# Splitting the x high-part copy into two halves and reordering the opening and tail schedules of tiles, key-max products and the last PV product

A Trainium2 kernel in raw Bass, reviewed for correctness before it was run.

## The reference

~~~python
import numpy as np
import jax
import jax.numpy as jnp
def _softmax(x, axis=-1):
    return jax.nn.softmax(x, axis=axis)
def _gelu(x):
    return jax.nn.gelu(x, approximate=True)
def _silu(x):
    return jax.nn.silu(x)
def _sigmoid(x):
    return jax.nn.sigmoid(x)
def _layernorm(x, axis=-1, eps=1e-5):
    m = jnp.mean(x, axis=axis, keepdims=True)
    v = jnp.var(x, axis=axis, keepdims=True)
    return (x - m) / jnp.sqrt(v + eps)
def _scatter_add(tgt, idx, src, axis=0):
    return tgt.at[idx].add(src)
def _segment_sum(src, seg, n):
    return jax.ops.segment_sum(src, seg, n)
kernel_name = 'mk_conv_seq_d1_conv_nchw192_8aa788'
def setup_inputs(seed: int = 0):
    np.random.seed(seed)
    _w = jnp.asarray
    def _rec_inputs():
        import jax
        import jax.numpy as jnp
        _gk = jax.random.key(seed)
        x = -0.0001538 + 1 * jax.random.normal(jax.random.fold_in(_gk, 1), (8, 192, 64, 64), jnp.float32)
        return x
    x = _rec_inputs()
    def _L0_conv_setup():
        import jax, jax.numpy as jnp
        import numpy as np
        LATENT = 96
        RDK = LATENT ** 0.5
        key = jax.random.key(seed)
        k1, k2, k3, k4, k5 = jax.random.split(key, 5)
        B, C, H, W = (8, 192, 64, 64)
        x = jax.random.normal(k1, (B, C, H, W), dtype=jnp.float32)
        Wt = jax.random.normal(k2, (3 * LATENT, C), dtype=jnp.float32) * 0.05
        bt = jax.random.normal(k3, (3 * LATENT,), dtype=jnp.float32) * 0.05
        Wd = jax.random.normal(k4, (C, LATENT), dtype=jnp.float32) * 0.05
        bd = jax.random.normal(k5, (C,), dtype=jnp.float32) * 0.05
        return {'x': x, 'Wt': Wt, 'bt': bt, 'Wd': Wd, 'bd': bd}
    _L0_conv_all = _L0_conv_setup()
    _L0_conv_in = {k: v for k, v in _L0_conv_all.items() if k in ('Wt', 'bt', 'Wd', 'bd', )}
    del _L0_conv_all
    return {
        "x": x,
        "L0_conv_Wt": _L0_conv_in["Wt"],
        "L0_conv_bt": _L0_conv_in["bt"],
        "L0_conv_Wd": _L0_conv_in["Wd"],
        "L0_conv_bd": _L0_conv_in["bd"],
    }
def reference(x, L0_conv_Wt, L0_conv_bt, L0_conv_Wd, L0_conv_bd):
    import jax
    import jax.numpy as jnp
    def _L0_conv_ref(x, Wt, bt, Wd, bd):
        import jax, jax.numpy as jnp
        import numpy as np
        LATENT = 96
        RDK = LATENT ** 0.5
        B, C, H, W = x.shape
        N = H * W
        t = jnp.einsum('bchw,oc->bohw', x, Wt) + bt[None, :, None, None]
        Q = t[:, :LATENT]
        V = t[:, LATENT:2 * LATENT]
        K = t[:, 2 * LATENT:]
        Qf = Q.reshape(B, LATENT, N)
        Vf = V.reshape(B, LATENT, N)
        Kf = K.reshape(B, LATENT, N)
        score = jnp.einsum('bcq,bck->bqk', Qf, Kf) / jnp.asarray(RDK, x.dtype)
        index = jax.nn.softmax(score, axis=1)
        out = jnp.einsum('bcq,bqk->bck', Vf, index).reshape(B, LATENT, H, W)
        out = jnp.einsum('bchw,oc->bohw', out, Wd) + bd[None, :, None, None]
        return out + x
    def _gn(v, G=32, eps=1e-5):
        B_, C_, H_, W_ = v.shape
        g = v.reshape(B_, G, C_ // G, H_, W_)
        m = jnp.mean(g, axis=(2, 3, 4), keepdims=True)
        s = jnp.var(g, axis=(2, 3, 4), keepdims=True)
        return ((g - m) / jnp.sqrt(s + eps)).reshape(v.shape)
    def _ln_c(v, eps=1e-6):
        m = jnp.mean(v, axis=1, keepdims=True)
        s = jnp.var(v, axis=1, keepdims=True)
        return (v - m) / jnp.sqrt(s + eps)
    def _ln_t(v, eps=1e-5):
        m = jnp.mean(v, axis=-1, keepdims=True)
        s = jnp.var(v, axis=-1, keepdims=True)
        return (v - m) / jnp.sqrt(s + eps)
    def _to_tokens(v):
        B_, C_, H_, W_ = v.shape
        return v.reshape(B_, C_, H_ * W_).transpose(0, 2, 1)
    def _from_tokens(t, like):
        B_, C_, H_, W_ = like.shape
        return t.transpose(0, 2, 1).reshape(B_, C_, H_, W_)
    x = _L0_conv_ref(x, L0_conv_Wt, L0_conv_bt, L0_conv_Wd, L0_conv_bd)
    return x
_drawn_inputs = setup_inputs
def setup_inputs(seed=0):
    import zlib
    import numpy as np
    out = dict(_drawn_inputs(seed))
    spreads = {}
    factors = {'L0_conv_Wt': 4.226}
    for name, (base, spread) in spreads.items():
        noise = np.random.default_rng([zlib.crc32(name.encode()), seed]).standard_normal(out[name].shape)
        drawn = base * np.exp(spread * noise) if base else spread * noise
        out[name] = jnp.asarray(drawn.astype(out[name].dtype))
    for name, factor in factors.items():
        out[name] = (out[name] * factor).astype(out[name].dtype)
    return out
~~~

## The kernel before

This version passed the check below.

~~~python
from contextlib import ExitStack
import concourse.bass as bass
from concourse import mybir
F32 = mybir.dt.float32
F32R = mybir.dt.float32r
ALU = mybir.AluOpType
ACT = mybir.ActivationFunctionType
AX = mybir.AxisListType
def attention_conv_kernel(nc, x, wt, bt, wd, out):
    B, C, N = x.shape
    L = wd.shape[0] - 1
    W3 = 3 * L
    P = 128
    R = C - P
    HALVES = 2
    CH = C // HALVES
    CHUNK = 512
    CHUNKS = N // CHUNK
    QT = N // P
    KT = CHUNK // P
    QB = N // CHUNK
    MAXES = KT * QB
    VG = 4
    MADE = 3 * QB
    SCALE = float(L) ** -0.5
    RING = 4
    LAG = 2
    STAGES = 4
    XRING = 4
    INVERT_SLOT = 6
    PROJECT_SLOT = [16, 19]
    MAX_IN_SLOT = [[n for n in range(MAXES) if 1 + n * 26 // MAXES == t] for t in range(QT)]
    LAST_PROJECT_SLOT = [17, 19]
    LAST_MAX_IN_SLOT = [[t - 6] if t >= 6 else [] for t in range(QT)]
    TILES = [(kind, i) for i in range(QB - 1) for kind in "kqv"]
    TILES = TILES[:-1] + [("q", QB - 1), ("k", QB - 1), ("v", QB - 2), ("v", QB - 1)]
    TILE_SLOTS = {("k", 0): 3}
    for i in range(QB - 1):
        TILE_SLOTS.setdefault(("k", i), 4 * i + {4: 4, 5: 3}.get(i, 2))
        TILE_SLOTS["q", i] = 4 * i + (5 if i == 4 else 4)
        TILE_SLOTS["v", i] = 4 * i + (6 if i in (3, 4) else 5)
    del TILE_SLOTS["v", QB - 2]
    TILE_IN_SLOT = {t: TILES.index(tile) for tile, t in TILE_SLOTS.items()}
    SPLIT_IN_SLOT = {max(0, 4 * i - 2): i for i in range(QB)}
    IN_SLOTS = len(TILE_IN_SLOT)
    Q_LAST = TILES.index(("q", QB - 1))
    TILE_BANK = []
    for u in range(len(TILES)):
        TILE_BANK.append(0 if u == 0 or TILES[u] == ("v", 3) else 1 - TILE_BANK[-1])
    BEFORE_PROJECT = TILES.index(("k", 3))
    AFTER_PROJECT = TILES.index(("k", 4))
    def tile_before(u):
        return max([w + 1 for w in range(u) if TILE_BANK[w] == TILE_BANK[u]], default=0)
    def tiles_of(i):
        return max(u for u, (_, w) in enumerate(TILES) if w == i) + 1
    def last_q(n):
        return TILES.index(("q", n // KT)) + 1
    FIRST_LEFT = QT - 6
    TAIL = [("tile", IN_SLOTS), ("pv", QT - 2), ("max", FIRST_LEFT), ("max", FIRST_LEFT + 1), ("pv", QT - 1),
            ("max", MAXES - 4), ("max", MAXES - 3), ("tile", IN_SLOTS + 1), ("max", MAXES - 2), ("max", MAXES - 1),
            ("tile", IN_SLOTS + 2), ("tile", IN_SLOTS + 3)]
    START = []
    for u, (kind, i) in enumerate(TILES[:IN_SLOTS - 2]):
        START.append(("tile", u))
        if kind == "v":
            START += [("max", n) for n in range(KT * i, KT * i + KT)]
    START += [("tile", IN_SLOTS - 2), ("tile", IN_SLOTS - 1)] + [("max", n) for n in range(KT * (QB - 2), FIRST_LEFT)]
    START += [e for e in TAIL if e[0] != "pv"]
    y_view = out.rearrange("b (h c) n -> b c h n", h=HALVES)
    x_view = x.rearrange("b (h c) n -> b c h n", h=HALVES)
    ctx = ExitStack()
    with ctx:
        def sb(name, shape, dt=F32):
            return ctx.enter_context(nc.sbuf_tensor(name, shape, dt))
        def bank(name):
            return ctx.enter_context(nc.psum_tensor(name, [P, CHUNK], F32))
        def sem(name):
            return ctx.enter_context(nc.semaphore(name))
        x_stage = sb("x_stage", [P, STAGES, 2, CHUNK])
        x_hi = sb("x_hi", [P, XRING, 2, CHUNK], F32R)
        x_lo = sb("x_lo", [P, XRING, 2, CHUNK], F32R)
        wa_in = sb("wa_in", [P, W3])
        wa_hi = sb("wa_hi", [P, W3], F32R)
        wa_lo = sb("wa_lo", [P, W3], F32R)
        wb_mix = sb("wb_mix", [P, W3], F32R)
        wb_bias = sb("wb_bias", [R + 2, W3], F32R)
        bias_lo = sb("bias_lo", [R + 2, W3], F32R)
        wd_hi = sb("wd_hi", [L + 1, C], F32R)
        wd_lo = sb("wd_lo", [L + 1, C], F32R)
        q_hi = sb("q_hi", [L + 1, N], F32R)
        q_lo = sb("q_lo", [L, N], F32R)
        k_hi = sb("k_hi", [L + 1, N], F32R)
        k_lo = sb("k_lo", [L, N], F32R)
        v_hi = sb("v_hi", [P, QT, L + 2], F32R)
        v_lo = sb("v_lo", [P, QT, L + 2], F32R)
        k_max = sb("k_max", [L, KT, P], F32R)
        part_max = sb("part_max", [P, KT, QB])
        neg_max = sb("neg_max", [P, KT], F32R)
        p_hi = sb("p_hi", [P, RING, CHUNK], F32R)
        p_lo = sb("p_lo", [P, RING, CHUNK], F32R)
        acc_sb = sb("acc_sb", [L + 1, CHUNK])
        sums = sb("sums", [P, KT])
        inverse = sb("inverse", [P, KT])
        inverse_row = sb("inverse_row", [1, CHUNK])
        inverse_all = sb("inverse_all", [P, CHUNK])
        att = sb("att", [L + 1, CHUNK])
        att_hi = sb("att_hi", [L + 1, CHUNK], F32R)
        att_lo = sb("att_lo", [L + 1, CHUNK], F32R)
        x_res = sb("x_res", [CH, HALVES, CHUNK])
        y_sb = sb("y_sb", [CH, HALVES, CHUNK])
        wb_in = x_stage[:, STAGES - 2, 1, 0:W3]
        bias_in = x_stage[R:R + 2, STAGES - 1, 0, 0:W3]
        wd_in = x_stage[0:L + 1, STAGES - 1, 1, 0:C]
        s_bank = [bank(f"s_bank{i}") for i in range(RING)]
        m_bank = [bank(f"m_bank{i}") for i in range(2)]
        y_bank = bank("y_bank")
        acc_bank = bank("acc_bank")
        tile_banks = [s_bank[RING - 1], y_bank]
        def s_of(t, making):
            return s_bank[t % (RING - 1 if making else RING)][:, :]
        weights_in = sem("weights_in")
        w_hi_done = sem("w_hi_done")
        w_lo_done = sem("w_lo_done")
        bias_moved = sem("bias_moved")
        ones_set = sem("ones_set")
        x_in = [sem(f"x_in{i}") for i in range(STAGES)]
        x_hi_done = sem("x_hi_done")
        x_lo_done = sem("x_lo_done")
        made = sem("made")
        hi_done = sem("hi_done")
        lo_done = sem("lo_done")
        k_copied = sem("k_copied")
        max_made = sem("max_made")
        max_taken = sem("max_taken")
        neg_max_done = sem("neg_max_done")
        max_row_in = sem("max_row_in")
        s_made = sem("s_made")
        p_hi_done = sem("p_hi_done")
        p_done = sem("p_done")
        p_lo_done = sem("p_lo_done")
        pv_done = sem("pv_done")
        acc_out = sem("acc_out")
        sums_in = sem("sums_in")
        inverse_done = sem("inverse_done")
        inverse_row_in = sem("inverse_row_in")
        inverse_spread = sem("inverse_spread")
        att_done = sem("att_done")
        y_made = sem("y_made")
        x_res_in = sem("x_res_in")
        y_done = sem("y_done")
        y_out = sem("y_out")
        def cols(j):
            return bass.ds(j * CHUNK, CHUNK)
        def is_zero(v):
            return isinstance(v, int) and v == 0
        def walk(eng, start, chunk):
            start()
            chunk(0, 0, 0, first=True)
            with eng.Fori(0, B - 1) as b:
                c = b * CHUNKS
                with eng.Fori(1, CHUNKS - 1) as j:
                    chunk(c + j, b, j)
                chunk(c + CHUNKS - 1, b, CHUNKS - 1, making=True)
                chunk(c + CHUNKS, b + 1, 0, first=True)
            c = (B - 1) * CHUNKS
            with eng.Fori(1, CHUNKS - 1) as j:
                chunk(c + j, B - 1, j)
            chunk(c + CHUNKS - 1, B - 1, CHUNKS - 1, final=True)
        def load_x(eng, b, j):
            stage = j % STAGES
            for dst, c0, c1, part in ((slice(0, R), P, C, 1), (slice(R, P), P, C, 1), (slice(0, P), 0, P, 0)):
                eng.dma_start(x_stage[dst, stage, part, :], x[b, c0:c1, cols(j)]).then_inc(x_in[stage], 16)
        block = ctx.enter_context(nc.Block())
        @block.sync
        def _(sp):
            def y_stored(c):
                sp.wait_ge(y_out, 16 * (c + 1))
            def move_max_row(c, j, stored=None):
                sp.wait_ge(neg_max_done, c + 1)
                if stored is not None:
                    y_stored(stored)
                row = k_hi[L:L + 1, cols(j)].rearrange("o (p t) -> o p t", t=KT)
                sp.dma_start(row.bitcast(F32), neg_max[:, :].bitcast(F32)).then_inc(max_row_in, 16)
            def finish(c, b, j):
                sp.dma_start(x_res[:, :, :], x_view[b, :, :, cols(j)]).then_inc(x_res_in, 16)
                sp.wait_ge(acc_out, c + 1)
                sp.dma_start(sums[:, :], acc_sb[0:1, :].rearrange("o (p t) -> o p t", t=KT)).then_inc(sums_in, 16)
                sp.wait_ge(inverse_done, c + 1)
                sp.dma_start(inverse_row[0:1, :].rearrange("o (p t) -> o p t", t=KT), inverse[:, :])\
                    .then_inc(inverse_row_in, 16)
                sp.wait_ge(inverse_row_in, 16 * (c + 1))
                sp.dma_start(inverse_all[:, :], inverse_row[0:1, None, :].to_broadcast([1, P, CHUNK]))\
                    .then_inc(inverse_spread, 16)
                sp.wait_ge(y_done, HALVES * (c + 1))
                sp.dma_start(y_view[b, :, :, cols(j)], y_sb[:, :, :]).then_inc(y_out, 16)
            def start():
                move_max_row(0, 0)
            def chunk(c, b, j, first=False, making=False, final=False):
                if making:
                    sp.wait_ge(made, MADE * (b + 1))
                    for i in range(2):
                        load_x(sp, b + 1, i)
                if not first:
                    finish(c - 1, b, j - 1)
                elif not is_zero(c):
                    finish(c - 1, b - 1, CHUNKS - 1)
                if final:
                    y_stored(c - 1)
                else:
                    move_max_row(c + 1, 0 if making else j + 1, None if is_zero(c) else c - 1)
            for src, dst in ((wt[0:P, :], wa_in[:, :]), (wt[P:C, :], wb_in[0:R, :]), (wt[P:C, :], wb_in[R:P, :]),
                             (bt.to_broadcast([2, W3]), bias_in), (wd, wd_in)):
                sp.dma_start(dst, src).then_inc(weights_in, 16)
            for j in range(2):
                load_x(sp, 0, j)
            sp.wait_ge(w_lo_done, 4)
            sp.dma_start(wb_bias[R + 1:R + 2, :].bitcast(F32), bias_lo[R:R + 1, :].bitcast(F32)).then_inc(bias_moved, 16)
            walk(sp, start, chunk)
            finish(B * CHUNKS - 1, B - 1, CHUNKS - 1)
            y_stored(B * CHUNKS - 1)
        @block.gpsimd
        def _(pool):
            def split_x(b, j):
                pool.wait_ge(x_hi_done, QB * b + j + 1)
                for part, rows in ((0, P), (1, R)):
                    nc.gpsimd.tensor_tensor(x_lo[0:rows, j % XRING, part, :], x_stage[0:rows, j % STAGES, part, :],
                                            x_hi[0:rows, j % XRING, part, :], ALU.subtract).then_inc(x_lo_done, 1)
            def finish(c):
                pool.wait_ge(inverse_spread, 16 * (c + 1))
                for dst in (att, att_hi):
                    nc.gpsimd.tensor_tensor(dst[:, :], acc_sb[:, :], inverse_all[0:L + 1, :], ALU.mult)\
                        .then_inc(att_done, 1)
                pool.wait_ge(att_done, 3 * c + 2)
                nc.gpsimd.tensor_tensor(att_lo[:, :], att[:, :], att_hi[:, :], ALU.subtract).then_inc(att_done, 1)
            def start():
                for j in range(QB):
                    split_x(0, j)
            def chunk(c, b, j, first=False, making=False, final=False):
                if making:
                    for i in range(3):
                        split_x(b + 1, i)
                if not is_zero(c):
                    finish(c - 1)
                if making:
                    for i in range(3, QB):
                        split_x(b + 1, i)
            nc.gpsimd.memset(v_hi[:, :, 0:1].bitcast(F32), 1.0).then_inc(ones_set, 1)
            nc.gpsimd.memset(v_lo[:, :, 0:1].bitcast(F32), 0.0).then_inc(ones_set, 1)
            walk(pool, start, chunk)
            finish(B * CHUNKS - 1)
        @block.tensor
        def _(pe):
            def max_product(c, n):
                if n == 0:
                    pe.wait_ge(k_copied, c + 1)
                if n >= 2:
                    pe.wait_ge(max_taken, MAXES * c + n - 1)
                kt, qb = n % KT, n // KT
                nc.tensor.matmul(m_bank[n % 2][:, :], k_max[:, kt, :], q_hi[0:L, qb * CHUNK:(qb + 1) * CHUNK],
                                 start=True, stop=True).then_inc(max_made, 1)
            def max_product_made(b, n):
                if n % KT == 0:
                    pe.wait_ge(hi_done, MADE * b + last_q(n))
                max_product(CHUNKS * b, n)
            def make_tile(b, u, c=None):
                kind, i = TILES[u]
                if tile_before(u):
                    pe.wait_ge(lo_done, MADE * b + tile_before(u))
                if u == AFTER_PROJECT and c is not None:
                    pe.wait_ge(y_done, HALVES * c)
                pe.wait_ge(x_lo_done, 2 * (QB * b + i + 1))
                r = i % XRING
                dst = tile_banks[TILE_BANK[u]]
                if kind == "v":
                    s = slice(L, 2 * L)
                    for t in range(VG):
                        q = slice(t * P, (t + 1) * P)
                        o = dst[:, t * L:(t + 1) * L]
                        nc.tensor.matmul(o, x_stage[:, i % STAGES, 0, q], wa_in[:, s], start=True, stop=False)
                        nc.tensor.matmul(o, x_hi[:, r, 1, q], wb_mix[:, s], start=False, stop=False)
                        last = nc.tensor.matmul(o, x_lo[0:R + 2, r, 1, q], wb_bias[:, s], start=False, stop=True)
                else:
                    s = slice(0, L) if kind == "q" else slice(2 * L, 3 * L)
                    o = dst[0:L, :]
                    nc.tensor.matmul(o, wa_hi[:, s], x_hi[:, r, 0, :], start=True, stop=False)
                    nc.tensor.matmul(o, wa_lo[:, s], x_hi[:, r, 0, :], start=False, stop=False)
                    nc.tensor.matmul(o, wa_hi[:, s], x_lo[:, r, 0, :], start=False, stop=False)
                    nc.tensor.matmul(o, wb_mix[:, s], x_hi[:, r, 1, :], start=False, stop=False)
                    last = nc.tensor.matmul(o, wb_bias[:, s], x_lo[0:R + 2, r, 1, :], start=False, stop=True)
                last.then_inc(made, 1)
            def start():
                for what, n in START:
                    if what == "tile":
                        make_tile(0, n)
                    else:
                        max_product_made(0, n)
            def add_pv(c, t):
                pe.wait_ge(p_lo_done, QT * c + t + 1)
                for i, (v, p) in enumerate(((v_hi, p_hi), (v_lo, p_hi), (v_hi, p_lo))):
                    last = nc.tensor.matmul(acc_bank[0:L + 1, :], v[:, t, 0:L + 1], p[:, t % RING, :],
                                            start=(t == 0 and i == 0), stop=(t == QT - 1 and i == 2))
                last.then_inc(pv_done, 1)
            def project(c, h):
                if h == 0:
                    pe.wait_ge(att_done, 3 * (c + 1))
                else:
                    pe.wait_ge(y_done, HALVES * c + h)
                s = slice(h * CH, (h + 1) * CH)
                nc.tensor.matmul(y_bank[0:CH, :], wd_hi[:, s], att_hi[:, :], start=True, stop=False)
                nc.tensor.matmul(y_bank[0:CH, :], wd_lo[:, s], att_hi[:, :], start=False, stop=False)
                nc.tensor.matmul(y_bank[0:CH, :], wd_hi[:, s], att_lo[:, :], start=False, stop=True)\
                    .then_inc(y_made, 1)
            def chunk(c, b, j, first=False, making=False, final=False):
                pe.wait_ge(max_row_in, 16 * (c + 1))
                if first:
                    pe.wait_ge(lo_done, MADE * b + Q_LAST + 1)
                projects = LAST_PROJECT_SLOT if making else PROJECT_SLOT
                for t in range(QT):
                    if first and t == RING - 1:
                        pe.wait_ge(lo_done, MADE * (b + 1))
                    q = slice(t * P, (t + 1) * P)
                    dst = s_of(t, making)
                    nc.tensor.matmul(dst, q_hi[:, q], k_hi[:, cols(j)], start=True, stop=False)
                    nc.tensor.matmul(dst, q_hi[0:L, q], k_lo[:, cols(j)], start=False, stop=False)
                    nc.tensor.matmul(dst, q_lo[:, q], k_hi[0:L, cols(j)], start=False, stop=True).then_inc(s_made, 1)
                    if not making and not final:
                        for n in MAX_IN_SLOT[t]:
                            max_product(c + 1, n)
                    if t in projects and not is_zero(c):
                        if making and t == projects[0]:
                            pe.wait_ge(lo_done, MADE * (b + 1) + BEFORE_PROJECT + 1)
                        project(c - 1, projects.index(t))
                    if t == LAG and not is_zero(c):
                        pe.wait_ge(acc_out, c)
                    if t >= LAG:
                        add_pv(c, t - LAG)
                    elif t == 0 and not first:
                        for w in range(QT - LAG, QT):
                            add_pv(c - 1, w)
                    if making:
                        for n in LAST_MAX_IN_SLOT[t]:
                            max_product_made(b + 1, n)
                        if t in TILE_IN_SLOT:
                            make_tile(b + 1, TILE_IN_SLOT[t], c)
                if making:
                    for what, n in TAIL:
                        if what == "tile":
                            make_tile(b + 1, n)
                        elif what == "pv":
                            add_pv(c, n)
                        else:
                            max_product_made(b + 1, n)
                elif final:
                    for t in range(QT - LAG, QT):
                        add_pv(c, t)
            pe.wait_ge(w_lo_done, 4)
            pe.wait_ge(w_hi_done, 4)
            pe.wait_ge(bias_moved, 16)
            pe.wait_ge(ones_set, 4)
            walk(pe, start, chunk)
            for h in range(HALVES):
                project(B * CHUNKS - 1, h)
        @block.scalar
        def _(act):
            def split_x(b, j):
                if j >= XRING:
                    act.wait_ge(made, MADE * b + tiles_of(j - XRING))
                if 1 <= j < QB - 1:
                    if j + 1 >= STAGES:
                        act.wait_ge(made, MADE * b + tiles_of(j + 1 - STAGES))
                        act.wait_ge(x_lo_done, 2 * (QB * b + j + 2 - STAGES))
                    elif is_zero(b):
                        act.wait_ge(w_lo_done, 4)
                    load_x(act, b, j + 1)
                act.wait_ge(x_in[j % STAGES], 48 * (QB // STAGES * b + j // STAGES + 1))
                nc.scalar.activation(x_hi[:, j % XRING, :, :], x_stage[:, j % STAGES, :, :], ACT.Copy)\
                    .then_inc(x_hi_done, 1)
            def copy_k(c, j):
                src = k_hi[0:L, cols(j)].rearrange("l (p t) -> l t p", t=KT)
                nc.scalar.activation(k_max[:, :, :], src, ACT.Copy).then_inc(k_copied, 1)
            def store_acc(c):
                act.wait_ge(pv_done, QT * (c + 1))
                nc.scalar.activation(acc_sb[:, :], acc_bank[0:L + 1, :], ACT.Copy).then_inc(acc_out, 1)
            def tile_hi(b, u):
                kind, i = TILES[u]
                act.wait_ge(made, MADE * b + u + 1)
                src = tile_banks[TILE_BANK[u]]
                if kind == "v":
                    nc.scalar.activation(v_hi[:, i * VG:(i + 1) * VG, 1:L + 1],
                                         src[:, 0:VG * L].rearrange("p (t l) -> p t l", t=VG), ACT.Copy)\
                        .then_inc(hi_done, 1)
                else:
                    dst = q_hi if kind == "q" else k_hi
                    nc.scalar.activation(dst[0:L, i * CHUNK:(i + 1) * CHUNK], src[0:L, :], ACT.Copy)\
                        .then_inc(hi_done, 1)
                if u == 0:
                    act.wait_ge(hi_done, MADE * b + 1)
                    copy_k(b * CHUNKS, 0)
            def start():
                split_x(0, 0)
                for u, (kind, i) in enumerate(TILES):
                    if kind == "k" and i < QB - 1:
                        split_x(0, i + 1)
                    tile_hi(0, u)
            def chunk(c, b, j, first=False, making=False, final=False):
                if not making and not final:
                    act.wait_ge(hi_done, MADE * (b + 1))
                    act.wait_ge(max_made, MAXES * (c + 1))
                    copy_k(c + 1, j + 1)
                for t in range(QT):
                    s = s_of(t, making)
                    act.wait_ge(s_made, QT * c + t + 1)
                    if t >= RING or not first:
                        act.wait_ge(pv_done, QT * c + t - RING + 1)
                    nc.scalar.activation(p_hi[:, t % RING, :], s, ACT.Exp, scale=SCALE).then_inc(p_hi_done, 1)
                    nc.scalar.activation(s, s, ACT.Exp, scale=SCALE).then_inc(p_done, 1)
                    if t == 0 and not first:
                        store_acc(c - 1)
                    if making:
                        if t in SPLIT_IN_SLOT:
                            split_x(b + 1, SPLIT_IN_SLOT[t])
                        if t in TILE_IN_SLOT:
                            tile_hi(b + 1, TILE_IN_SLOT[t])
                if making:
                    for what, n in TAIL:
                        if what == "tile":
                            tile_hi(b + 1, n)
                        elif what == "pv" and n == QT - 1:
                            store_acc(c)
                elif final:
                    store_acc(c)
            act.wait_ge(weights_in, 80)
            nc.scalar.activation(wa_hi[:, :], wa_in[:, :], ACT.Copy).then_inc(w_hi_done, 1)
            nc.scalar.activation(wb_mix[:, :], wb_in, ACT.Copy).then_inc(w_hi_done, 1)
            nc.scalar.activation(wb_bias[0:R, :], wb_in[0:R, :], ACT.Copy)
            nc.scalar.activation(wb_bias[R:R + 2, :], bias_in, ACT.Copy).then_inc(w_hi_done, 1)
            nc.scalar.activation(wd_hi[:, :], wd_in, ACT.Copy).then_inc(w_hi_done, 1)
            walk(act, start, chunk)
        @block.vector
        def _(dve):
            def take_max(c, n):
                dve.wait_ge(max_made, MAXES * c + n + 1)
                kt, qb = n % KT, n // KT
                nc.vector.tensor_reduce(part_max[:, kt, qb:qb + 1], m_bank[n % 2][:, :], axis=AX.X, op=ALU.max)\
                    .then_inc(max_taken, 1)
                if n == MAXES - 1:
                    dve.wait_ge(max_taken, MAXES * (c + 1))
                    if not is_zero(c):
                        dve.wait_ge(max_row_in, 16 * c)
                    nc.vector.tensor_reduce(neg_max[:, :], part_max[:, :, :], axis=AX.X, op=ALU.max, negate=True)\
                        .then_inc(neg_max_done, 1)
            def tile_lo(b, u):
                kind, i = TILES[u]
                dve.wait_ge(hi_done, MADE * b + u + 1)
                src = tile_banks[TILE_BANK[u]]
                if kind == "v":
                    at = (slice(None), slice(i * VG, (i + 1) * VG), slice(1, L + 1))
                    nc.vector.tensor_tensor(v_lo[at], src[:, 0:VG * L].rearrange("p (t l) -> p t l", t=VG),
                                            v_hi[at], ALU.subtract).then_inc(lo_done, 1)
                else:
                    hi, lo = (q_hi, q_lo) if kind == "q" else (k_hi, k_lo)
                    at = (slice(0, L), slice(i * CHUNK, (i + 1) * CHUNK))
                    nc.vector.tensor_tensor(lo[at], src[0:L, :], hi[at], ALU.subtract).then_inc(lo_done, 1)
            def start():
                for what, n in START:
                    if what == "tile":
                        tile_lo(0, n)
                    elif what == "max":
                        take_max(0, n)
            def invert(c):
                dve.wait_ge(sums_in, 16 * (c + 1))
                nc.vector.reciprocal(inverse[:, :], sums[:, :]).then_inc(inverse_done, 1)
            def add_x(c, h):
                if h == 0:
                    dve.wait_ge(x_res_in, 16 * (c + 1))
                dve.wait_ge(y_made, HALVES * c + h + 1)
                nc.vector.tensor_tensor(y_sb[:, h, :], y_bank[0:CH, :], x_res[:, h, :], ALU.add).then_inc(y_done, 1)
            def chunk(c, b, j, first=False, making=False, final=False):
                projects = LAST_PROJECT_SLOT if making else PROJECT_SLOT
                for t in range(QT):
                    if making:
                        for n in LAST_MAX_IN_SLOT[t]:
                            take_max(c + 1, n)
                    elif not final:
                        for n in MAX_IN_SLOT[t]:
                            take_max(c + 1, n)
                    dve.wait_ge(p_done, QT * c + t + 1)
                    nc.vector.tensor_tensor(p_lo[:, t % RING, :], s_of(t, making), p_hi[:, t % RING, :],
                                            ALU.subtract).then_inc(p_lo_done, 1)
                    if not is_zero(c):
                        if t == INVERT_SLOT:
                            invert(c - 1)
                        if t in projects:
                            add_x(c - 1, projects.index(t))
                    if making and t in TILE_IN_SLOT:
                        tile_lo(b + 1, TILE_IN_SLOT[t])
                if making:
                    tile_lo(b + 1, IN_SLOTS)
                    for n in range(FIRST_LEFT, MAXES):
                        take_max(c + 1, n)
                    for u in range(IN_SLOTS + 1, MADE):
                        tile_lo(b + 1, u)
            nc.vector.memset(x_lo[R:R + 2, :, 1, :].bitcast(F32), 1.0).then_inc(ones_set, 1)
            nc.vector.memset(q_hi[L:L + 1, :].bitcast(F32), 1.0).then_inc(ones_set, 1)
            dve.wait_ge(w_hi_done, 4)
            nc.vector.tensor_tensor(wa_lo[:, :], wa_in[:, :], wa_hi[:, :], ALU.subtract).then_inc(w_lo_done, 1)
            nc.vector.tensor_tensor(wb_mix[R:P, :], wb_in[R:P, :], wb_mix[R:P, :], ALU.subtract).then_inc(w_lo_done, 1)
            nc.vector.tensor_tensor(bias_lo[R:R + 2, :], bias_in, wb_bias[R:R + 2, :], ALU.subtract)\
                .then_inc(w_lo_done, 1)
            nc.vector.tensor_tensor(wd_lo[:, :], wd_in, wd_hi[:, :], ALU.subtract).then_inc(w_lo_done, 1)
            walk(dve, start, chunk)
            invert(B * CHUNKS - 1)
            for h in range(HALVES):
                add_x(B * CHUNKS - 1, h)
def kernel(x, L0_conv_Wt, L0_conv_bt, L0_conv_Wd, L0_conv_bd):
    import numpy as np
    import concourse.bacc as bacc
    from concourse.bass_utils import run_bass_kernel_spmd
    x = np.asarray(x)
    w, bt, wd, bd = (np.asarray(a) for a in (L0_conv_Wt, L0_conv_bt, L0_conv_Wd, L0_conv_bd))
    B, C, H, W = x.shape
    arrays = {
        "x_dram": np.ascontiguousarray(x.reshape(B, C, H * W)),
        "wt_dram": np.ascontiguousarray(w.T),
        "bt_dram": np.ascontiguousarray(bt[None]),
        "wd_dram": np.ascontiguousarray(np.concatenate([bd[None], wd.T])),
    }
    nc = bacc.Bacc("TRN2", target_bir_lowering=False, num_devices=1)
    args = [nc.dram_tensor(n, a.shape, mybir.dt.from_np(a.dtype), kind="ExternalInput").ap() for n, a in arrays.items()]
    out = nc.dram_tensor("out_dram", arrays["x_dram"].shape, mybir.dt.from_np(x.dtype), kind="ExternalOutput").ap()
    attention_conv_kernel(nc, *args, out)
    r = run_bass_kernel_spmd(nc, [arrays], core_ids=[0])
    return r.results[0]["out_dram"].reshape(B, C, H, W)
~~~

## The change

The rounding copy of each x chunk on the Scalar engine is cut into two instructions, one per channel part. GpSimd can then start on the first part's remainder earlier, and the Scalar engine's work spreads over two adjacent slots. In the opening, key-max products are issued in pairs after the V and K tiles. The Vector engine takes each pair's maxima before the remainder of the tile just made, so it does not wait for the Scalar engine. In the batch tail, the last PV product moves behind the max products so the next batch's row maximum is ready sooner.

~~~diff
--- before.py
+++ after.py
@@ -40,9 +40,9 @@
         TILE_SLOTS["q", i] = 4 * i + (5 if i == 4 else 4)
         TILE_SLOTS["v", i] = 4 * i + (6 if i in (3, 4) else 5)
     del TILE_SLOTS["v", QB - 2]
     TILE_IN_SLOT = {t: TILES.index(tile) for tile, t in TILE_SLOTS.items()}
-    SPLIT_IN_SLOT = {max(0, 4 * i - 2): i for i in range(QB)}
+    SPLIT_IN_SLOT = {max(0, 4 * i - 2) + part: (i, part) for i in range(QB) for part in range(2)}
     IN_SLOTS = len(TILE_IN_SLOT)
     Q_LAST = TILES.index(("q", QB - 1))
     TILE_BANK = []
     for u in range(len(TILES)):
@@ -55,18 +55,27 @@
         return max(u for u, (_, w) in enumerate(TILES) if w == i) + 1
     def last_q(n):
         return TILES.index(("q", n // KT)) + 1
     FIRST_LEFT = QT - 6
-    TAIL = [("tile", IN_SLOTS), ("pv", QT - 2), ("max", FIRST_LEFT), ("max", FIRST_LEFT + 1), ("pv", QT - 1),
+    TAIL = [("tile", IN_SLOTS), ("pv", QT - 2), ("max", FIRST_LEFT), ("max", FIRST_LEFT + 1),
             ("max", MAXES - 4), ("max", MAXES - 3), ("tile", IN_SLOTS + 1), ("max", MAXES - 2), ("max", MAXES - 1),
-            ("tile", IN_SLOTS + 2), ("tile", IN_SLOTS + 3)]
+            ("pv", QT - 1), ("tile", IN_SLOTS + 2), ("tile", IN_SLOTS + 3)]
     START = []
-    for u, (kind, i) in enumerate(TILES[:IN_SLOTS - 2]):
+    for u, (kind, i) in enumerate(TILES[:IN_SLOTS]):
         START.append(("tile", u))
-        if kind == "v":
-            START += [("max", n) for n in range(KT * i, KT * i + KT)]
-    START += [("tile", IN_SLOTS - 2), ("tile", IN_SLOTS - 1)] + [("max", n) for n in range(KT * (QB - 2), FIRST_LEFT)]
+        if u > 1 and kind != "q":
+            START += [("max", n) for n in (range(KT * i, KT * i + 2) if kind == "v" else range(KT * i - 2, KT * i))]
+    START += [("max", n) for n in range(KT * (QB - 2), FIRST_LEFT)]
     START += [e for e in TAIL if e[0] != "pv"]
+    START_DVE = []
+    for e in START:
+        if e[0] == "max" and START_DVE and START_DVE[-1][0] == "tile":
+            held = START_DVE.pop()
+            START_DVE += [e, held]
+        elif e[0] == "max" and len(START_DVE) > 1 and START_DVE[-2][0] == "max":
+            START_DVE.insert(-1, e)
+        else:
+            START_DVE.append(e)
     y_view = out.rearrange("b (h c) n -> b c h n", h=HALVES)
     x_view = x.rearrange("b (h c) n -> b c h n", h=HALVES)
     ctx = ExitStack()
     with ctx:
@@ -220,10 +229,10 @@
             y_stored(B * CHUNKS - 1)
         @block.gpsimd
         def _(pool):
             def split_x(b, j):
-                pool.wait_ge(x_hi_done, QB * b + j + 1)
                 for part, rows in ((0, P), (1, R)):
+                    pool.wait_ge(x_hi_done, 2 * (QB * b + j) + part + 1)
                     nc.gpsimd.tensor_tensor(x_lo[0:rows, j % XRING, part, :], x_stage[0:rows, j % STAGES, part, :],
                                             x_hi[0:rows, j % XRING, part, :], ALU.subtract).then_inc(x_lo_done, 1)
             def finish(c):
                 pool.wait_ge(inverse_spread, 16 * (c + 1))
@@ -361,9 +370,14 @@
             for h in range(HALVES):
                 project(B * CHUNKS - 1, h)
         @block.scalar
         def _(act):
-            def split_x(b, j):
+            def split_x(b, j, part):
+                if part == 0:
+                    load_next(b, j)
+                nc.scalar.activation(x_hi[:, j % XRING, part, :], x_stage[:, j % STAGES, part, :], ACT.Copy)\
+                    .then_inc(x_hi_done, 1)
+            def load_next(b, j):
                 if j >= XRING:
                     act.wait_ge(made, MADE * b + tiles_of(j - XRING))
                 if 1 <= j < QB - 1:
                     if j + 1 >= STAGES:
@@ -372,10 +386,8 @@
                     elif is_zero(b):
                         act.wait_ge(w_lo_done, 4)
                     load_x(act, b, j + 1)
                 act.wait_ge(x_in[j % STAGES], 48 * (QB // STAGES * b + j // STAGES + 1))
-                nc.scalar.activation(x_hi[:, j % XRING, :, :], x_stage[:, j % STAGES, :, :], ACT.Copy)\
-                    .then_inc(x_hi_done, 1)
             def copy_k(c, j):
                 src = k_hi[0:L, cols(j)].rearrange("l (p t) -> l t p", t=KT)
                 nc.scalar.activation(k_max[:, :, :], src, ACT.Copy).then_inc(k_copied, 1)
             def store_acc(c):
@@ -396,12 +408,14 @@
                 if u == 0:
                     act.wait_ge(hi_done, MADE * b + 1)
                     copy_k(b * CHUNKS, 0)
             def start():
-                split_x(0, 0)
+                for part in range(2):
+                    split_x(0, 0, part)
                 for u, (kind, i) in enumerate(TILES):
                     if kind == "k" and i < QB - 1:
-                        split_x(0, i + 1)
+                        for part in range(2):
+                            split_x(0, i + 1, part)
                     tile_hi(0, u)
             def chunk(c, b, j, first=False, making=False, final=False):
                 if not making and not final:
                     act.wait_ge(hi_done, MADE * (b + 1))
@@ -417,9 +431,9 @@
                     if t == 0 and not first:
                         store_acc(c - 1)
                     if making:
                         if t in SPLIT_IN_SLOT:
-                            split_x(b + 1, SPLIT_IN_SLOT[t])
+                            split_x(b + 1, *SPLIT_IN_SLOT[t])
                         if t in TILE_IN_SLOT:
                             tile_hi(b + 1, TILE_IN_SLOT[t])
                 if making:
                     for what, n in TAIL:
@@ -461,9 +475,9 @@
                     hi, lo = (q_hi, q_lo) if kind == "q" else (k_hi, k_lo)
                     at = (slice(0, L), slice(i * CHUNK, (i + 1) * CHUNK))
                     nc.vector.tensor_tensor(lo[at], src[0:L, :], hi[at], ALU.subtract).then_inc(lo_done, 1)
             def start():
-                for what, n in START:
+                for what, n in START_DVE:
                     if what == "tile":
                         tile_lo(0, n)
                     elif what == "max":
                         take_max(0, n)
~~~

## The check

The check is the build for the chip, then a run in the instruction-level simulator with its race detector on. The run must end, and the outputs must be finite and agree with the reference within bounds. The ways it can end:

A. it passes
B. a data race: two accesses to the same memory (SBUF, PSUM or DRAM) that nothing orders, a PSUM bank conflict among them
C. a semaphore race: a wait that different increments can meet, or an increment or clear that is not ordered with a wait and can change what the wait sees
D. deadlock or hang: instructions wait on each other for ever, whether the build finds the cycle, the simulator stops, or the run times out
E. NaN or inf turns up in an output or on the way
F. wrong values: finite, but they differ from the reference by more than the check allows
G. a read of memory that was never written or still holds another tile's data, or an access out of bounds
H. the build refuses the kernel: no space, an operand or instruction that the hardware rules do not allow, or a check of the builder such as low-precision accumulation
I. the chip stops the program with an error

## The review, before the run

Constants used: QB=8, KT=4, MADE=24, MAXES=32, QT=32, IN_SLOTS=20, FIRST_LEFT=26. TILES runs k0 q0 v0 … k6 q6 (0 to 19), then q7, k7, v6, v7 (20 to 23).

**Opening order, deadlock.** This is the riskiest area, because PE and DVE now walk different lists.
- PE runs t0 t1 t2 m0 m1 t3 m2 m3 t4 t5 m4 m5 t6 m6 m7 and so on. It ends t18 m22 m23 t19 m24 m25 t20 m26–m29 t21 m30 m31 t22 t23.
- The indices run 0 to 31 without gap: `v` gives 4i and 4i+1, the next `k` gives 4i+2 and 4i+3.
- In START_DVE a tile is always last when a max arrives, so only the first branch fires. Each run of maxima moves ahead of exactly one tile: t0 t1 m0 m1 t2 m2 m3 t3 t4 m4 m5 t5 … m24 m25 t19 m26–m29 t20 m30 m31 t21 t22 t23.
- When DVE blocks on a max behind tile u, all remainders below u are done. PE needs `tile_before(u)` to reach that max, which is u-1 in general, 11 for u=11 and 10 for u=12. All are met; t11 needs t10's remainder, and DVE does t10 before m12.
- PE's next tile, u+1, normally needs lo_done of u, which is tile u-1. For t13 it needs 12, and DVE finishes t11 before m14.
- `max_taken >= n - 1` refers to m(n-2), which is earlier in DVE order every time.
- `last_q` waits at n%4==0: m24 needs hi_done 20 after t19, and m28 needs 21 after t20. The Scalar engine still follows TILES order, so both arrive.

**x_hi_done counts.**
- There are now 16 increments per batch. The only waiter uses `2 * (QB * b + j) + part + 1`, and ACT issues in that same order.
- PE waits on x_lo_done for both parts, so it also sees both halves of x_hi.

**x_hi, x_lo and x_stage reuse.**
- `load_next` runs at part 0 and contains the `made` wait for tiles_of(j-4). Part 1 follows it on the same engine.
- x_in≥48 covers all three loads, both parts included.
- GpSimd's write of x_lo follows x_hi_done and so inherits the `made` wait.
- The refill of stage j+1 still waits on `x_lo_done` for both parts of j-3.
- GpSimd reading part 0 while ACT writes part 1 touches disjoint bytes.

**Split slots in the making chunk.**
- The keys are 0,1,2,3,6,7,10,11,14,15,18,19,22,23,26,27, all distinct.
- First users are k0 at 3, k1 at 6, k2 at 10, k3 at 14, k4 at 20, k5 at 23, k6 at 26, and q7 in the tail. Second halves land at 1, 3, 7, 11, 15, 19, 23, 27, each earlier than its user.
- For its exponentials, ACT at slot t needs only S products and PV that PE has issued by then.
- GpSimd's `finish(c - 1)` between splits 2 and 3 needs DVE slot 6 only, so k3 at slot 14 can be met.
- Split 6 at slot 22 needs made 12, which is v3 at slot 18.

**Tail.**
- PE: t20 pv30 m26–m29 t21 m30 m31 pv31 t22 t23. ACT: hi20 hi21 store_acc hi22 hi23. DVE is unchanged: t20 m26–m31 t21 t22 t23.
- t21 needs lo 20, t22 needs lo 21, t23 needs lo 22; none depends on store_acc.
- v7 overwrites the V columns that pv30 and pv31 read, but hi23 waits for made 24, after pv31 in PE order. v6 overwrites columns read by pv24 to pv27 only.
- hi21 writes k_hi of chunk 7 after every S product of that chunk.
- The next chunk skips the pv_done wait for t<4, but `store_acc(c)` still comes first on ACT with `pv_done >= QT*(c+1)`.
- acc_bank stays an open group alone in its bank; its next start waits acc_out.

**PSUM.** m_bank, tile banks, y_bank and acc_bank keep their guards (max_taken, lo_done, y_done, acc_out). No bank gains an unordered user.

**Shapes, dtypes, numerics.** Each half is [128, 512], with the same cast and the same products. Order changes affect no sum, since PV still adds t in order.

Least trust: the START_DVE construction against PE's bank waits around v3 and at t20/t21. The counts close there.

A 92%, B 3%, C 1%, D 2%, E 0%, F 1%, G 0.5%, H 0.5%, I 0%.

Forecast: A

## The result

The version passed the check.

## An earlier try

An earlier version of this change deadlocked:

~~~text
DeadlockException: Deadlock detected!
simulate(): machine quiescent with 18 timeline(s) still parked — deadlock:
  core 0 I-176: parked on SemWait { wait: SyncWait { sync_type: semaphore, id: 117, ant_name: Some("neg_max_done"), wait_mode: sem_ge_reg, wait_value: None, wait_reg: Some("SP_tmp_173") }, receive_overhead_ns: 0 }
  core 0 I-2232: parked on DeviceAcquire { device: Engine { engine: PE, component: WAIT_STAGE }, role: OTHER, parts: DeviceParts { mask: 65535, mode: 0 } }
  core 0 I-2232: parked on SemWait { wait: SyncWait { sync_type: semaphore, id: 110, ant_name: Some("x_lo_done"), wait_mode: sem_ge_reg, wait_value: None, wait_reg: Some("PE_tmp_2229") }, receive_overhead_ns: 29 }
  core 0 I-2233: parked on DeviceAcquire { device: Engine { engine: PE, component: WAIT_STAGE }, role: OTHER, parts: DeviceParts { mask: 65535, mode: 0 } }
  core 0 I-2234: parked on DeviceAcquire { device: Engine { engine: PE, component: WAIT_STAGE }, role: OTHER, parts: DeviceParts { mask: 65535, mode: 0 } }
  core 0 I-2235: parked on DeviceAcquire { device: Engine { engine: PE, component: WAIT_STAGE }, role: OTHER, parts: DeviceParts { mask: 65535, mode: 0 } }
[cut]
~~~

From that version to this one:

~~~diff
--- before.py
+++ after.py
@@ -41,7 +41,7 @@
         TILE_SLOTS["v", i] = 4 * i + (6 if i in (3, 4) else 5)
     del TILE_SLOTS["v", QB - 2]
     TILE_IN_SLOT = {t: TILES.index(tile) for tile, t in TILE_SLOTS.items()}
-    SPLIT_IN_SLOT = {max(1, 4 * i - 2) + part: (i, part) for i in range(QB) for part in range(2)}
+    SPLIT_IN_SLOT = {max(0, 4 * i - 2) + part: (i, part) for i in range(QB) for part in range(2)}
     IN_SLOTS = len(TILE_IN_SLOT)
     Q_LAST = TILES.index(("q", QB - 1))
     TILE_BANK = []
~~~

## Which parts matter

Each of these was run through the same check:

- the change without its part at lines 376 to 377 (from `nc.scalar.activation(x_hi[:, j % XRING, :, :], x_stage[:, j % STAGES, `) of the kernel before: failed with a data race ("RaceCondition: Single-core race (core 0) / WRITE(x_hi) without proper synchronization with prior op WRITE(x_hi) which is Activation instruction #6, but this WRITE is only synchronized with Activation instructions through #0. / Prior Instruction I-3461 : ACT Activation wait:S[x_in0]>=48 out=[dt.float32r@x_hi_set:[[4096, 128], [1, 1024]]] in=[dt.float32@x_stage_set:[[4096, 128], [1, 1024]], 0, 1, 0] func=ActivationFunctionType.Copy  update:S[x_hi_done]++1")

## Why

**The slot map and the x_hi_done counts decide this change.** GpSimd waits with `pool.wait_ge(x_hi_done, 2 * (QB * b + j) + part + 1)`. With QB = 8, the Scalar engine must make 16 increments per batch, in the order (0,0), (0,1), (1,0) and so on.

In the passing version `max(0, 4 * i - 2) + part` gives keys 0, 1, 2, 3, 6, 7, 10, 11, 14, 15, 18, 19, 22, 23, 26, 27. These are 16 distinct keys.

The earlier try used `max(1, 4 * i - 2) + part`. Chunk 0 then took keys 1 and 2, and chunk 1 took keys 2 and 3. Key 2 was written twice, so (1, 0) silently replaced (0, 1) and 15 entries remained.

**How that try deadlocks, in code order.**
- The opening does not use the map, so it gives 16 increments. The first `making` chunk adds 15, and the total stops at 31 after slot 27.
- From (0, 1) up to k6 each remainder's wait is met one increment late, by the following split. k0 in slot 3 needs x_lo_done 18, and x_hi_done reaches 18 in slot 2. k6 in slot 26 needs 30, which arrives in slot 26.
- Nothing follows (7, 1). GpSimd waits for x_hi_done 32 before its last subtraction.
- The first tail entry on PE is q7, which waits with `pe.wait_ge(x_lo_done, 2 * (QB * b + i + 1))`, here 2 * (8 + 7 + 1) = 32. The count stands at 31.
- The Scalar engine has passed its last split and waits in `tile_hi` for `made` of q7. PE waits for GpSimd, GpSimd for the Scalar engine, and the Scalar engine for PE.

The tool shows a PE instruction parked on `x_lo_done` and an SP one on `neg_max_done`, which fits. The wait values sit in registers and are not printed. Changing that one line turned the deadlock into a pass.

**One writer per byte of x_hi.** The old two-part activation had to leave `load_next`. The run that kept it failed with `WRITE(x_hi) without proper synchronization with prior op WRITE(x_hi)`. The prior write is 1024 wide, both parts, and its wait `S[x_in0]>=48` is the one for batch 0, chunk 0. The new `part` write overlaps it on the same engine with no wait between. In the passing version the two writes cover disjoint halves.

**Reuse of x_hi and x_stage.** For j ≥ 4 the `made` wait in `load_next` precedes part 0, and part 1 follows in program order. For j < 4 in the next batch, SP's `sp.wait_ge(made, MADE * (b + 1))` precedes its loads of chunks 0 and 1, and the Scalar engine's `x_in` wait carries that order on to its own loads of chunks 2 and 3 and to its writes of x_hi. Within a batch a refill still waits on `x_lo_done` for both parts.

**Opening order.** START_DVE moves each run of maxima ahead of exactly one tile. While DVE holds back tile u, the remainders that PE needs to issue those maxima are all earlier ones. The tight case is t11, where `tile_before(11)` is 11; DVE does t10 before m12. Holding back t10 together with t11 would break this (not run).

**Tail.** `("pv", QT - 1)` still precedes v7, whose high and low parts overwrite V columns that this product reads. `store_acc` on the Scalar engine moved with it, since both walk TAIL. Placing the product after v7 would leave that overwrite unordered with the read, since the wait on `made` for v7 would no longer cover the product (not run).

**Not settled.** No run isolates START_DVE or the new TAIL. They rest on the counts above and on the pass as a whole. No timing is shown.

## On a chip

Whether the finer split saves time on a chip is left open. The Trainium skill, page "SBUF — State Buffer", says a Vector instruction with two SBUF inputs and a GpSimd instruction that reads SBUF exclude each other through a shared port. GpSimd's subtractions read SBUF, but on the Vector engine it is the four weight remainders before the walk that have two SBUF inputs; its later subtractions and additions take one input from PSUM. No measured time is shown.

## The review in hindsight

The forecast was right. The step that decided it was writing out the map: "The keys are 0,1,2,3,6,7,10,11,14,15,18,19,22,23,26,27, all distinct", together with "There are now 16 increments per batch". This is exactly the check that exposes the earlier try, where two chunks shared key 2. The review also compared each second half's slot with the first tile that uses it.

The walk through START_DVE was sound, including t11 and the remark that, when a max arrives, only the first branch fires.

There is one real gap. Reuse of x_hi was closed with "`load_next` runs at part 0 and contains the `made` wait for tiles_of(j-4)". That wait stands under `if j >= XRING`, so it says nothing about chunks 0 to 3 of the next batch. Those are ordered by SP's `sp.wait_ge(made, MADE * (b + 1))` before its loads of chunks 0 and 1 and then by the Scalar engine's `x_in` wait, which precedes its own loads of chunks 2 and 3. The review did not name SP's wait. The conclusion still holds.

The review gave least trust to the START_DVE construction. The slip that an earlier try really made was in the slot map, which the review had checked.

## What to carry to other kernels

When one instruction is split in two and both halves are placed by a dictionary of slots, write out all keys and check that none repeats, because a repeated key drops an instruction without complaint. Then compare the increments left per trip with the waits. One missing increment can be hidden by each later one and stop the machine only at the last consumer. When a write is moved into smaller pieces, check that the original is gone: in the run above the race detector refused two overlapping writes on the same engine with no wait between them.
